# A change to a kernel

A Trainium2 kernel in Tile for eight cores. Each change is traced through the code before it is run; then its result is given, and at the end why.

## The inputs

From the reference program:

~~~python
kernel_name = 'mk_hybrid_d1_jaxref_r8_c20243'
~~~

The reference program's inputs, by name, type and shape, before any split over the cores:

~~~text
L0_attn_a_x: bfloat16 [4, 512, 256]
L0_attn_a_w_qkv: bfloat16 [256, 768]
L0_attn_a_w_out: bfloat16 [256, 256]
L0_attn_a_ln_scale: bfloat16 [16]
L0_attn_a_ln_bias: bfloat16 [16]
L0_attn_b_Wq: bfloat16 [256, 256]
L0_attn_b_Wk: bfloat16 [256, 256]
L0_attn_b_Wv: bfloat16 [256, 256]
L0_attn_b_Wo: bfloat16 [256, 256]
L0_ffn_router_w: bfloat16 [32, 256]
L0_ffn_expert_bias: bfloat16 [32]
L0_ffn_gate_w: bfloat16 [32, 128, 256]
L0_ffn_up_w: bfloat16 [32, 128, 256]
L0_ffn_down_w: bfloat16 [32, 256, 128]
L0_ffn_shared_gate_w: bfloat16 [128, 256]
L0_ffn_shared_up_w: bfloat16 [128, 256]
L0_ffn_shared_down_w: bfloat16 [256, 128]
~~~

## The kernel

This version passes the check below.

~~~python
import numpy as np
import ml_dtypes
import concourse.bass as bass
from concourse import mybir
F32 = mybir.dt.float32
F32R = mybir.dt.float32r
BF = mybir.dt.bfloat16
F16 = mybir.dt.float16
ALU = mybir.AluOpType
AF = mybir.ActivationFunctionType
AX = mybir.AxisListType
LAG = 6
SHIFT = 42.0
def input_shard_spec():
    return {"L0_attn_a_x": (("core_a", "core_b"), None, None)}
def _tables():
    t = {}
    inv = 1.0 / 10000.0 ** (np.arange(0, 16, 2, dtype=np.float64) / 16)
    dd = np.arange(128) % 16
    def table(tok):
        ang = inv[dd % 8][:, None] * tok[None, :]
        return np.concatenate([np.cos(ang), np.sin(ang) * np.where(dd < 8, 1.0, -1.0)[:, None]], 1).astype(np.float32)
    tok = np.zeros(512)
    r = np.arange(64)
    for kt in range(4):
        tok[kt * 128:kt * 128 + 64] = 2 * (64 * kt + r)
        tok[kt * 128 + 64:kt * 128 + 128] = 2 * (64 * kt + r) + 1
    t["csk"] = table(tok)
    q = np.zeros((2, 128, 576), np.float32)
    for c in range(2):
        q[c, :, :512] = table(2.0 * np.arange(256) + c)
        p = np.arange(128)[:, None]
        i = np.arange(64)[None, :]
        q[c, :, 512:] = np.where(p < 64, p <= i, (p - 64) <= i - 1 + c)
    t["csq"] = q
    blk = np.kron(np.eye(8), np.ones((16, 16)))
    C = np.eye(128) - blk / 16
    P = np.zeros((128, 128))
    for r_ in range(128):
        P[r_, r_ ^ 8] = 1
    con = np.zeros((128, 640), np.float32)
    con[:, 0:128] = C.T
    con[:, 128:256] = (C @ P).T
    con[:, 256:384] = blk / 16
    con[:, 384:512] = np.eye(128)
    for m in range(128):
        con[m, 512 + m // 32] = float(m % 32 == 16)
    t["con"] = con
    cb = np.zeros((128, 512 + 128 + 512 + 256 + 1), np.float32)
    cb[:, 0:128] = np.eye(128)
    cb[:, 128:256] = np.eye(128) - 1.0 / 256
    cb[:, 256:384] = -1.0 / 256
    cb[:, 384:512] = 1.0
    o = 640
    for half in range(2):
        for s in range(4):
            for d in range(16):
                cb[64 * half + 16 * s + d, o + 256 * half + 32 * s + d] = 1
                cb[64 * half + 16 * s + d, o + 256 * half + 128 + 32 * s + 16 + d] = 1
    o = 1152
    for half in range(2):
        for s in range(4):
            for d in range(16):
                cb[64 * half + 16 * s + d, o + 128 * half + 32 * s + d] = 1
                cb[64 * half + 16 * s + d, o + 128 * half + 32 * s + 16 + d] = 1
    cb[:, 1408] = -((np.arange(128) % 32) >= 16).astype(np.float32)
    t["cb"] = cb.astype(ml_dtypes.bfloat16)
    rep = np.zeros((16, 128), np.float32)
    for m in range(128):
        rep[m % 16, m] = 1
    t["rep"] = rep.astype(ml_dtypes.bfloat16)
    return t
def kernel(tc, ins, outs):
    nc = tc.nc
    T = _tables()
    D = {k: nc.inline_tensor(v, name="c_" + k) for k, v in T.items()}
    pid = nc.partition_id()
    with tc.tile_pool(name="sb", bufs=1) as sb, \
            tc.tile_pool(name="dr", bufs=1, space=bass.MemoryType.DRAM) as dr, \
            tc.tile_pool(name="ps", bufs=3, space=bass.MemoryType.PSUM) as ps, \
            tc.tile_pool(name="pm", bufs=2, space=bass.MemoryType.PSUM) as pm, \
            tc.manual_schedule(engines={mybir.EngineType.Activation}):
        _body(tc, nc, ins, outs[0], D, ins["L0_attn_a_x"], pid, sb, dr, ps, pm)
def _body(tc, nc, ins, out, D, x, pid, sb, dr, ps, pm):
    V, A, G, PE, SY = nc.vector, nc.scalar, nc.gpsimd, nc.tensor, nc.sync
    c = pid % 2
    EXPSET, SILUSET = "natural_log_exp_and_others", "silu_and_others"
    def big(dt=F32):
        return ps.tile([128, 1024 if dt == F32 else 2048], dt, name="big", tag="big")
    def med():
        return pm.tile([128, 512], F32, name="med", tag="med")
    def phase(name, **k):
        cm = tc.tile_pool(name=name, bufs=1, **k)
        return cm, cm.__enter__()
    A.preload_act_table_set(EXPSET)
    pa_cm, pa = phase("pa")
    xk = pa.tile([128, 4, 256], BF, name="xk")
    xv = x[0].rearrange("(k r two) d -> two r k d", r=64, two=2)
    SY.dma_start(out=xk[0:64], in_=xv[0])
    SY.dma_start(out=xk[64:128], in_=xv[1])
    wqkv = pa.tile([128, 2, 768], BF, name="wqkv")
    A.dma_start(out=wqkv[:], in_=ins["L0_attn_a_w_qkv"][:, :].rearrange("(c p) n -> p c n", p=128))
    cb = sb.tile([128, 1409], BF, name="cb")
    A.dma_start(out=cb[:], in_=D["cb"][:, :])
    con = sb.tile([128, 640], F32, name="con")
    A.dma_start(out=con[:], in_=D["con"][:, :])
    csk = pa.tile([128, 1024], F32, name="csk")
    SY.dma_start(out=csk[:], in_=D["csk"][:, :])
    xo = sb.tile([128, 2, 256], BF, name="xo")
    xov = x[0].rearrange("(t p two) d -> two p t d", p=128, two=2)
    SY.dma_start(out=xo[:], in_=xov[bass.ds(c, 1)].rearrange("o r k d -> (o r) k d"))
    csq = sb.tile([128, 576], F32, name="csq")
    SY.dma_start(out=csq[:], in_=D["csq"][bass.ds(c, 1)].rearrange("o p n -> (o p) n"))
    mk = csq[:, 512:576]
    rep = sb.tile([16, 128], BF, name="rep")
    A.dma_start(out=rep[:], in_=D["rep"][:, :])
    lnsb = sb.tile([16, 2], BF, name="lnsb")
    A.dma_start(out=lnsb[:, 0:1], in_=ins["L0_attn_a_ln_scale"][:].rearrange("(p o) -> p o", o=1))
    A.dma_start(out=lnsb[:, 1:2], in_=ins["L0_attn_a_ln_bias"][:].rearrange("(p o) -> p o", o=1))
    ebias = sb.tile([128, 32], BF, name="ebias")
    A.dma_start(out=ebias[:], in_=ins["L0_ffn_expert_bias"][:].partition_broadcast(128))
    woA = pa.tile([128, 4, 256], BF, name="woA")
    G.memset(woA[:], 0.0)
    wov = ins["L0_attn_a_w_out"][:, :].rearrange("(q s d) n -> s d q n", s=4, d=16)
    for s in range(4):
        SY.dma_start(out=woA[32 * s:32 * s + 16], in_=wov[s])
    identb = cb[:, 0:128]
    ident = con[:, 384:512]
    sel4 = con[:, 512:516]
    def tr(name, src, shape, pool=None):
        t = (pool or sb).tile(shape, BF, name=name)
        SY.dma_start_transpose(out=t[:], in_=src)
        return t
    rwT = tr("rwT", ins["L0_ffn_router_w"][:, :], [128, 2, 32])
    sgT = tr("sgT", ins["L0_ffn_shared_gate_w"][:, :], [128, 2, 128])
    suT = tr("suT", ins["L0_ffn_shared_up_w"][:, :], [128, 2, 128])
    sdT = tr("sdT", ins["L0_ffn_shared_down_w"][:, :], [128, 1, 256])
    dT = tr("dT", ins["L0_ffn_down_w"][:, :, :].rearrange("e d i -> (e d) i"), [128, 1, 8192], pa)
    gT = tr("gT", ins["L0_ffn_gate_w"][:, :, :].rearrange("e i d -> (e i) d"), [128, 2, 4096])
    uT = tr("uT", ins["L0_ffn_up_w"][:, :, :].rearrange("e i d -> (e i) d"), [128, 2, 4096])
    wqT = tr("wqT", ins["L0_attn_b_Wq"][:, :], [128, 2, 256], pa)
    wkT = tr("wkT", ins["L0_attn_b_Wk"][:, :], [128, 2, 256], pa)
    wvT = tr("wvT", ins["L0_attn_b_Wv"][:, :], [128, 2, 256])
    woT = tr("woT", ins["L0_attn_b_Wo"][:, :], [128, 2, 256], pa)
    eps = sb.tile([128, 1], F32, name="eps")
    V.memset(eps[:], 1e-5)
    zb = sb.tile([128, 512], BF, name="zb")
    V.memset(zb[:], 0.0)
    shift = sb.tile([128, 1], F32, name="shift")
    V.memset(shift[:], -SHIFT)
    o16 = sb.tile([128, 64], F32, name="o16")
    V.memset(o16[:], 1.0)
    wu = med()
    for i in range(8):
        PE.matmul(wu[:], zb[:, 0:128], zb[:], start=True, stop=True)
    Vz = sb.tile([128, 4, 4, 16, 32], F32R, name="Vz")
    for k in range(4):
        G.memset(Vz[:, k].bitcast(F32), 0.0)
    for k in range(4):
        for q in range(4):
            G.tensor_copy(out=Vz[:, k, q, 0:16:5, 16:32], in_=o16[:].rearrange("p (s d) -> p s d", d=16))
    st = pa.tile([128, 6, 6], F32, name="st")
    mv = pa.tile([128, 6, 2], F32, name="mv")
    ev = pa.tile([128, 6], F32, name="ev")
    evD = pa.tile([128, 6, 128], BF, name="evD")
    def stats(ks, src):
        for j, k in enumerate(ks):
            V.bn_stats(out=st[:, k], in_=src[:, j])
        for k in ks:
            V.bn_aggr(out=mv[:, k], in_=st[:, k])
        V.tensor_scalar(out=ev[:, ks[0]:ks[-1] + 1], in0=mv[:, ks[0]:ks[-1] + 1, 1], scalar1=1e-5, scalar2=1e-5, op0=ALU.add, op1=ALU.mult)
        for k in ks:
            V.tensor_scalar(out=evD[:, k], in0=identb, scalar1=ev[:, k:k + 1], scalar2=None, op0=ALU.mult)
    whi = pa.tile([128, 2, 768], BF, name="whi")
    wlo = pa.tile([128, 2, 768], BF, name="wlo")
    def centre(a, b):
        wc = big()
        for ch in range(2):
            for k in range(2):
                PE.matmul(wc[:, 512 * ch:512 * ch + b - a], cb[:, 128:256] if k == ch else cb[:, 256:384], wqkv[:, k, a:b], start=k == 0, stop=k == 1)
        for ch in range(2):
            A.copy(whi[:, ch, a:b], wc[:, 512 * ch:512 * ch + b - a])
        for ch in range(2):
            V.tensor_tensor(out=wlo[:, ch, a:b], in0=wc[:, 512 * ch:512 * ch + b - a], in1=whi[:, ch, a:b], op=ALU.subtract)
    centre(0, 512)
    xT = pa.tile([128, 2, 512], BF, name="xT")
    tp = big(BF)
    for ch in range(2):
        for k in range(4):
            PE.transpose(out=tp[:, 1024 * ch + 128 * k:1024 * ch + 128 * k + 128], in_=xk[:, k, 128 * ch:128 * ch + 128], identity=identb)
    for ch in range(2):
        A.copy(xT[:, ch], tp[:, 1024 * ch:1024 * ch + 512])
    xTq = pa.tile([128, 2, 256], BF, name="xTq")
    tq = big(BF)
    for ch in range(2):
        for k in range(2):
            PE.transpose(out=tq[:, 256 * ch + 128 * k:256 * ch + 128 * k + 128], in_=xo[:, k, 128 * ch:128 * ch + 128], identity=identb)
    A.copy(xTq[:], tq[:, 0:512].rearrange("p (c n) -> p c n", c=2))
    stats([0, 1, 2, 3], xk)
    stats([4, 5], xo)
    lps = med()
    PE.matmul(lps[:, 0:2], rep[:], lnsb[:], start=True, stop=True)
    lsb = sb.tile([128, 2], F32, name="lsb")
    V.tensor_copy(out=lsb[:], in_=lps[:, 0:2])
    Br = sb.tile([128, 128], F32R, name="Br")
    V.tensor_copy(out=Br[:], in_=con[:, 256:384])
    lnv = pa.tile([128, 4], F32, name="lnv")
    A.activation(out=lnv[:], in_=mv[:, 0:4, 1], func=AF.Ln, bias=eps[:])
    rs4 = pa.tile([128, 4], F32, name="rs4")
    A.activation(out=rs4[:], in_=lnv[:], func=AF.Exp, scale=-0.5)
    K2 = sb.tile([128, 4, 512], F16, name="K2")
    Qh = sb.tile([128, 4, 256], F16, name="Qh")
    Ql = sb.tile([128, 4, 256], F16, name="Ql")
    W2 = [(whi, 0), (whi, 1), (wlo, 0), (wlo, 1)]
    def chain(kind):
        a = big()
        c_ps = a[:, 512:1024]
        if kind == "q":
            for g in range(2):
                for n, (w, ch) in enumerate(W2):
                    PE.matmul(a[:, 256 * g:256 * g + 256], w[:, ch, 128 * g:128 * g + 128], xTq[:, ch], start=n == 0, stop=n == 3)
        else:
            g = int(kind[1])
            for n, (w, ch) in enumerate(W2):
                PE.matmul(a[:, 0:512], w[:, ch, 256 + 128 * g:384 + 128 * g], xT[:, ch], start=n == 0, stop=n == 3)
        t1 = pa.tile([128, 512], F32, name="t1", tag="t1", bufs=2)
        t2 = pa.tile([128, 512], F32, name="t2", tag="t2", bufs=2)
        for i, t in enumerate((t1, t2)):
            if kind == "q":
                tb = csq[:, 256 * i:256 * i + 256].unsqueeze(1).to_broadcast([128, 2, 256])
                V.tensor_tensor(out=t[:].rearrange("p (g n) -> p g n", g=2), in0=a[:, 0:512].rearrange("p (g n) -> p g n", g=2), in1=tb, op=ALU.mult)
            else:
                V.tensor_tensor(out=t[:], in0=a[:, 0:512], in1=csk[:, 512 * i:512 * i + 512], op=ALU.mult)
        PE.matmul(c_ps, con[:, 0:128], t1[:], start=True, stop=False)
        PE.matmul(c_ps, con[:, 128:256], t2[:], start=False, stop=True)
        return c_ps
    def chain2(kind, c_ps):
        sq = pa.tile([128, 512], F32R, name="sq", tag="sq", bufs=2)
        A.activation(out=sq[:], in_=c_ps, func=AF.Square)
        var = med()
        PE.matmul(var[:], Br[:], sq[:], start=True, stop=False)
        ones = cb[:, 384:512]
        if kind == "q":
            for g in range(2):
                for k in range(2):
                    PE.matmul(var[:, 256 * g + 128 * k:256 * g + 128 * k + 128], ones, evD[:, 4 + k], start=False, stop=(g == 1 and k == 1))
        else:
            for k in range(4):
                PE.matmul(var[:, 128 * k:128 * k + 128], ones, evD[:, k], start=False, stop=k == 3)
        lnt = pa.tile([128, 512], F32, name="lnt", tag="lnt", bufs=2)
        A.activation(out=lnt[:], in_=var[:], func=AF.Ln)
        A.activation(out=lnt[:], in_=lnt[:], func=AF.Exp, scale=-0.5)
        z = pa.tile([128, 512], F32, name="z", tag="z", bufs=2)
        V.tensor_tensor(out=z[:], in0=c_ps, in1=lnt[:], op=ALU.mult)
        V.tensor_scalar(out=z[:], in0=z[:], scalar1=lsb[:, 0:1], scalar2=lsb[:, 1:2], op0=ALU.mult, op1=ALU.add)
        zh = pa.tile([128, 512], F16, name="zh", tag="zh", bufs=2)
        zl = pa.tile([128, 512], F16, name="zl", tag="zl", bufs=2)
        V.tensor_copy(out=zh[:], in_=z[:])
        V.tensor_tensor(out=zl[:], in0=z[:], in1=zh[:], op=ALU.subtract)
        return zh, zl
    def spread(kind, zh, zl):
        if kind == "q":
            for q in range(4):
                g, half = q // 2, q % 2
                sd = cb[:, 1152 + 128 * half:1280 + 128 * half]
                p = big()
                PE.matmul(p[:, 0:256], sd, zh[:, 256 * g:256 * g + 256], start=True, stop=True)
                PE.matmul(p[:, 256:512], sd, zl[:, 256 * g:256 * g + 256], start=True, stop=True)
                V.tensor_copy(out=Qh[:, q], in_=p[:, 0:256])
                A.copy(Ql[:, q], p[:, 256:512])
        else:
            g = int(kind[1])
            for half in range(2):
                o = 640 + 256 * half
                p = big()
                PE.matmul(p[:, 0:512], cb[:, o:o + 128], zh[:], start=True, stop=False)
                PE.matmul(p[:, 0:512], cb[:, o + 128:o + 256], zl[:], start=False, stop=True)
                if half:
                    A.copy(K2[:, 2 * g + half], p[:, 0:512])
                else:
                    V.tensor_copy(out=K2[:, 2 * g + half], in_=p[:, 0:512])
    ck0 = chain("k0")
    cq = chain("q")
    zk0 = chain2("k0", ck0)
    ck1 = chain("k1")
    zq = chain2("q", cq)
    spread("k0", *zk0)
    zk1 = chain2("k1", ck1)
    spread("q", *zq)
    centre(512, 768)
    vps = big()
    for k in range(4):
        for n, (w, ch) in enumerate(W2):
            PE.matmul(vps[:, 256 * k:256 * k + 256], xT[:, ch, 128 * k:128 * k + 128], w[:, ch, 512:768], start=n == 0, stop=n == 3)
    for k in range(4):
        V.tensor_scalar(out=Vz[:, k, :, 0:16:5, 0:16], in0=vps[:, 256 * k:256 * k + 256].rearrange("p (q s d) -> p q s d", s=4, d=16),
                        scalar1=rs4[:, k:k + 1], scalar2=None, op0=ALU.mult)
    spread("k1", *zk1)
    woAf = sb.tile([128, 4, 256], F32R, name="woAf")
    G.tensor_copy(out=woAf[:], in_=woA[:])
    rw32 = sb.tile([128, 2, 32], F32, name="rw32")
    G.tensor_copy(out=rw32[:], in_=rwT[:])
    sd32 = sb.tile([128, 256], F32R, name="sd32")
    G.tensor_copy(out=sd32[:], in_=sdT[:, 0])
    d32 = sb.tile([128, 8192], F32R, name="d32")
    for j in range(8):
        G.tensor_copy(out=d32[:, 1024 * j:1024 * j + 1024], in_=dT[:, 0, 1024 * j:1024 * j + 1024])
    wq2 = sb.tile([128, 2, 4, 4, 2, 16], BF, name="wq2")
    wk2 = sb.tile([128, 2, 4, 4, 2, 16], BF, name="wk2")
    for w2, w in ((wq2, wqT), (wk2, wkT)):
        for ch in range(2):
            for j in range(2):
                G.tensor_copy(out=w2[:, ch, :, :, j, :], in_=w[:, ch].rearrange("p (q s d) -> p q s d", s=4, d=16))
    woq = big()
    woB = sb.tile([128, 4, 256], F32R, name="woB")
    for q in range(4):
        PE.matmul(woq[:, 256 * q:256 * q + 256], cb[:, 640 + 256 * (q % 2):768 + 256 * (q % 2)], woT[:, q // 2], start=True, stop=True)
    V.tensor_copy(out=woB[:].rearrange("p a b -> p (a b)"), in_=woq[:])
    pa_cm.__exit__(None, None, None)
    def attn_core(mode, wo, xin, wk):
        batches = [("X", 0), ("X", 1), ("Y", 0), ("X", 2), ("X", 3)]
        O = [med(), med()]
        for o in O:
            PE.matmul(o[:], zb[:, 0:128], zb[:], start=True, stop=False, skip_group_check=True)
        def oq(q):
            return O[q % 2][:, 256 * (q // 2):256 * (q // 2) + 256]
        tiles = {}
        def segs(b):
            kind, q = batches[b]
            if kind == "X":
                return [(q, 0, 0), (q, 1, 256), (q, 3, 448)]
            return [(qq, 2, 128 * qq) for qq in range(4)]
        def s_mm(b):
            tiles[b] = [big(), big()]
            for (q, kt, off) in segs(b):
                n = 256 - 64 * kt
                for ps_, Qt in enumerate((Qh, Ql)):
                    for s in range(4):
                        o = 512 * (s % 2) + off
                        PE.matmul(tiles[b][s // 2][:, o:o + n], K2[32 * s:32 * s + 32, q, 128 * kt:128 * kt + 128],
                                  Qt[32 * s:32 * s + 32, q, 64 * kt:256], start=ps_ == 0, stop=ps_ == 1)
        sm = {}
        def diag(t, kind):
            if kind == "X":
                return [(t[:].rearrange("p (h n) -> p h n", n=256)[:, :, 0:64], 4),
                        (t[:].rearrange("p (h n) -> p h n", n=512)[:, :, 448:512], 2)]
            return [(t[:].rearrange("p (h n) -> p h n", n=128)[:, :, 0:64], 8)]
        def elem(u):
            b = u // 2
            src = tiles[b][u % 2]
            s4 = wk.tile([128, 1024], F32R, name="s4", tag="s4", bufs=4)
            if mode == "A":
                s2 = wk.tile([128, 1024], F32, name="s2", tag="s2", bufs=4)
                A.activation(out=s2[:], in_=src[:], func=AF.Square)
                for dv, m in diag(s2, batches[b][0]):
                    G.tensor_tensor(out=dv, in0=dv, in1=mk.unsqueeze(1).to_broadcast([128, m, 64]), op=ALU.mult)
                V.tensor_tensor(out=s4[:], in0=s2[:], in1=s2[:], op=ALU.mult)
            else:
                A.activation(out=s4[:], in_=src[:], func=AF.Exp, scale=0.25, bias=shift[:])
                for dv, m in diag(s4, batches[b][0]):
                    V.scalar_tensor_tensor(out=dv, in0=dv, scalar=3e38, in1=mk.unsqueeze(1).to_broadcast([128, m, 64]), op0=ALU.min, op1=ALU.mult)
            sm[u] = s4
        def av(u):
            b = u // 2
            for s in (2 * (u % 2), 2 * (u % 2) + 1):
                for (q, kt, off) in segs(b):
                    n = 256 - 64 * kt
                    o = 512 * (s % 2) + off
                    PE.matmul(oq(q)[:, 64 * kt:256], Vz[:, kt, q, 4 * s:4 * s + 4, :].rearrange("p a b -> p (a b)"),
                              sm[u][:, o:o + n], start=False, stop=(u == 9 and s == 3 and kt == 3), skip_group_check=True)
        oT = wk.tile([128, 4, 256], F32R, name="oT")
        den = wk.tile([128, 4, 8], F32, name="den")
        rc = wk.tile([128, 4, 8], F32, name="rc")
        def post(q):
            osb = wk.tile([128, 256], F32, name="osb", tag="osb", bufs=4)
            A.copy(osb[:], oq(q))
            dn = big()
            for t in range(2):
                PE.matmul(dn[:, 4 * t:4 * t + 4], osb[:, 128 * t:128 * t + 128], sel4, start=True, stop=True)
            V.reciprocal(out=rc[:, q], in_=dn[:, 0:8])
            if mode == "B":
                V.tensor_copy(out=den[:, q], in_=dn[:, 0:8])
            rx = wk.tile([128, 8, 32], F32, name="rx", tag="rx", bufs=2)
            V.tensor_copy(out=rx[:], in_=rc[:, q].unsqueeze(2).to_broadcast([128, 8, 32]))
            for t in range(2):
                PE.matmul(dn[:, 512 + 128 * t:640 + 128 * t], rx[:, 4 * t:4 * t + 4].rearrange("p a b -> p (a b)"), ident, start=True, stop=True)
            V.tensor_tensor(out=oT[:, q], in0=osb[:], in1=dn[:, 512:768], op=ALU.mult)
        s_mm(0)
        for b in range(5):
            elem(2 * b)
            elem(2 * b + 1)
            if b == 3:
                post(0)
                post(1)
            if b == 4:
                post(2)
            if b < 4:
                s_mm(b + 1)
            av(2 * b)
            av(2 * b + 1)
        post(3)
        xr = sb.tile([128, 2, 256], F32, name="x1", tag="xr", bufs=2)
        pj = big()
        for t in range(2):
            for q in range(4):
                PE.matmul(pj[:, 512 * t:512 * t + 256], oT[:, q, 128 * t:128 * t + 128], wo[:, q], start=q == 0, stop=q == 3)
        for t in range(2):
            V.tensor_tensor(out=xr[:, t], in0=pj[:, 512 * t:512 * t + 256], in1=xin[:, t], op=ALU.add)
        return xr
    def layernorm(xin, nm):
        s_ = sb.tile([128, 2, 6], F32, name="st" + nm)
        m_ = sb.tile([128, 2, 2], F32, name="mv" + nm)
        l_ = sb.tile([128, 2], F32, name="l" + nm)
        xn = sb.tile([128, 2, 256], F32, name="xn" + nm, tag="xn")
        tp = big()
        for t in range(2):
            V.bn_stats(out=s_[:, t], in_=xin[:, t])
            V.bn_aggr(out=m_[:, t], in_=s_[:, t])
            A.activation(out=l_[:, t:t + 1], in_=m_[:, t, 1:2], func=AF.Ln, bias=eps[:])
            A.activation(out=l_[:, t:t + 1], in_=l_[:, t:t + 1], func=AF.Exp, scale=-0.5)
            V.tensor_scalar(out=xn[:, t], in0=xin[:, t], scalar1=m_[:, t, 0:1], scalar2=l_[:, t:t + 1], op0=ALU.subtract, op1=ALU.mult)
            for ch in range(2):
                PE.transpose(out=tp[:, 512 * t + 128 * ch:512 * t + 128 * ch + 128], in_=xn[:, t, 128 * ch:128 * ch + 128], identity=ident)
        return [tp[:, 512 * t:512 * t + 256].rearrange("p (c n) -> p c n", n=128) for t in range(2)]
    def ffn(xin, nm, pf):
        tps = layernorm(xin, nm)
        x32 = pf.tile([128, 2, 256], F32, name="x32")
        x16 = pf.tile([128, 2, 256], F16, name="x16")
        for t in range(2):
            A.copy(x16[:, :, 128 * t:128 * t + 128], tps[t])
            V.tensor_copy(out=x32[:, :, 128 * t:128 * t + 128], in_=tps[t])
        lg = med()
        for t in range(2):
            for ch in range(2):
                PE.matmul(lg[:, 32 * t:32 * t + 32], x32[:, ch, 128 * t:128 * t + 128], rw32[:, ch], start=ch == 0, stop=ch == 1)
        def s64(n):
            return pf.tile([128, 2, 32], F32, name=n)
        l = lg[:, 0:64].rearrange("p (t e) -> p t e", e=32)
        ab, e, l1, tt_, rl, sp, sc, se, pn = (s64(n) for n in ("ab", "e", "l1", "tt", "rl", "sp", "sc", "se", "pn"))
        A.activation(out=ab[:], in_=l, func=AF.Abs)
        A.activation(out=e[:], in_=ab[:], func=AF.Exp, scale=-1.0)
        A.activation(out=l1[:], in_=e[:], func=AF.Ln, bias=1.0)
        V.tensor_scalar(out=rl[:], in0=l, scalar1=0.0, scalar2=None, op0=ALU.max)
        V.tensor_scalar(out=tt_[:], in0=e[:], scalar1=-0.5, scalar2=1.0, op0=ALU.mult, op1=ALU.add)
        V.tensor_tensor(out=tt_[:], in0=tt_[:], in1=e[:], op=ALU.mult)
        V.tensor_tensor(out=tt_[:], in0=tt_[:], in1=l1[:], op=ALU.max)
        V.scalar_tensor_tensor(out=sp[:], in0=tt_[:], scalar=1e-12, in1=rl[:], op0=ALU.max, op1=ALU.add)
        A.activation(out=sp[:], in_=sp[:], func=AF.Ln)
        V.tensor_scalar(out=rl[:], in0=l, scalar1=27.6310211, scalar2=0.0, op0=ALU.add, op1=ALU.min)
        V.tensor_tensor(out=sp[:], in0=sp[:], in1=rl[:], op=ALU.add)
        A.activation(out=sc[:], in_=sp[:], func=AF.Exp, scale=0.5)
        A.preload_act_table_set(SILUSET)
        V.tensor_tensor(out=se[:], in0=sc[:], in1=ebias[:].unsqueeze(1).to_broadcast([128, 2, 32]), op=ALU.add)
        m8 = pf.tile([128, 2, 8], F32, name="m8")
        sm = pf.tile([128, 2], F32, name="sm")
        for t in range(2):
            V.max(out=m8[:, t], in_=se[:, t])
            V.scalar_tensor_tensor(out=pn[:, t], in0=se[:, t], scalar=m8[:, t, 3:4], in1=sc[:, t], op0=ALU.is_ge, op1=ALU.mult)
        V.tensor_reduce(out=sm[:], in_=pn[:], axis=AX.X, op=ALU.add)
        V.tensor_scalar(out=sm[:], in0=sm[:], scalar1=1e-20, scalar2=None, op0=ALU.add)
        V.reciprocal(out=sm[:], in_=sm[:])
        for t in range(2):
            V.tensor_scalar(out=pn[:, t], in0=pn[:, t], scalar1=sm[:, t:t + 1], scalar2=None, op0=ALU.mult)
        pT = med()
        for t in range(2):
            PE.transpose(out=pT[0:32, 128 * t:128 * t + 128], in_=pn[:, t], identity=ident)
        pT16 = pf.tile([32, 256], F16, name="pT16")
        V.tensor_copy(out=pT16[:], in_=pT[0:32, 0:256])
        pd = dr.tile([32, 256], F16, name="pd" + nm)
        SY.dma_start(out=pd[:], in_=pT16[:])
        pb = []
        for j in range(4):
            t = pf.tile([128, 8, 256], F16, name=f"pb{j}")
            SY.dma_start(out=t[:], in_=pd[8 * j:8 * j + 8, :].partition_broadcast(128))
            pb.append(t)
        y = [med(), med()]
        SU, Hs = {}, {}
        def gu(i):
            P = big()
            if i < 0:
                ws, n = [(sgT, suT, 0)], 256
            else:
                ws, n = [(gT, uT, 256 * i), (gT, uT, 256 * i + 128)], 512
            for b in range(2):
                for j, w in enumerate(ws):
                    for ch in range(2):
                        PE.matmul(P[:, 512 * b + 256 * j:512 * b + 256 * j + 256], w[b][:, ch, w[2]:w[2] + 128], x16[:, ch], start=ch == 0, stop=ch == 1)
            gc = pf.tile([128, 512], F32, name="gc", tag="gc", bufs=2)
            V.tensor_scalar(out=gc[:, 0:n], in0=P[:, 0:n], scalar1=7.0, scalar2=-7.0, op0=ALU.min, op1=ALU.max)
            uc = pf.tile([128, 512], F32, name="uc", tag="uc", bufs=LAG + 2)
            A.copy(uc[:, 0:n], P[:, 512:512 + n])
            sg = pf.tile([128, 512], F32, name="sg", tag="sg", bufs=LAG + 2)
            A.activation(out=sg[:, 0:n], in_=gc[:, 0:n], func=AF.Silu)
            V.tensor_scalar(out=uc[:, 0:n], in0=uc[:, 0:n], scalar1=7.0, scalar2=-7.0, op0=ALU.min, op1=ALU.max)
            SU[i] = (sg, uc)
        def mul(i):
            sg, uc = SU[i]
            n = 256 if i < 0 else 512
            if i >= 0:
                G.tensor_tensor(out=uc[:], in0=uc[:], in1=pb[i // 4][:, 2 * (i % 4):2 * (i % 4) + 2].rearrange("p a b -> p (a b)"), op=ALU.mult)
            h = pf.tile([128, 512], F32R, name="h", tag="h", bufs=3)
            V.tensor_tensor(out=h[:, 0:n], in0=sg[:, 0:n], in1=uc[:, 0:n], op=ALU.mult)
            Hs[i] = h
        def down(i):
            for j in range(1 if i < 0 else 2):
                rhs = sd32[:] if i < 0 else d32[:, 512 * i + 256 * j:512 * i + 256 * j + 256]
                for t in range(2):
                    PE.matmul(y[t][:, 0:256], Hs[i][:, 256 * j + 128 * t:256 * j + 128 * t + 128], rhs,
                              start=i < 0, stop=(i == 15 and j == 1))
        for i in range(-1, 16 + LAG):
            if i < 16:
                gu(i)
            if i == 1:
                mul(-1)
                down(-1)
            if i - LAG >= 0:
                mul(i - LAG)
                down(i - LAG)
        A.preload_act_table_set(EXPSET)
        xout = sb.tile([128, 2, 256], F32, name="xo" + nm, tag="xr", bufs=2)
        for t in range(2):
            V.tensor_tensor(out=xout[:, t], in0=y[t][:, 0:256], in1=xin[:, t], op=ALU.add)
        return xout
    cm, wk = phase("wa", reuse_waits="tile")
    x1 = attn_core("A", woAf, xo, wk)
    cm.__exit__(None, None, None)
    cm, pf = phase("f1", reuse_waits="tile")
    x2 = ffn(x1, "f1", pf)
    cm.__exit__(None, None, None)
    cm, wk = phase("wb", reuse_waits="tile")
    tps = layernorm(x2, "b")
    mine = wk.tile([128, 2, 2, 256], BF, name="mine")
    for t in range(2):
        A.copy(mine[:, 0, :, 128 * t:128 * t + 128], tps[t])
        V.tensor_tensor(out=mine[:, 1, :, 128 * t:128 * t + 128], in0=tps[t], in1=mine[:, 0, :, 128 * t:128 * t + 128], op=ALU.subtract)
    every = wk.tile([128, 8, 1024], BF, name="every")
    with tc.collective(replica_groups=[list(range(8))], shared_outs=[every[:]], sems=1) as cc:
        (recv,) = cc.sems
        cc.remote_dma_broadcast_einops(every[:], mine[:].rearrange("p a b c -> p (a b c)"), remote_sem=recv, repeat="R p f -> S p R f")
        cc.wait_inc(recv, 16, acquire=[every[:]])
    xb = wk.tile([128, 4, 4, 2, 64], BF, name="xb")
    V.tensor_copy(out=xb[:, :, :, 0, :], in_=mine[:].rearrange("p a b (k r) -> p (a b) k r", r=64))
    ev8 = every[:].rearrange("p (b o) f -> p b o f", o=2)[:, bass.ds(pid // 2, 1), bass.ds(1 - c, 1), :].rearrange("p b o (a k r) -> p (b o a) k r", k=4, r=64)
    V.tensor_copy(out=xb[:, :, :, 1, :], in_=ev8)
    xbk = xb[:].rearrange("p a k s r -> p a (k s r)")
    for q in range(4):
        qp = big()
        for n in range(4):
            PE.matmul(qp[:, 0:256], wq2[:, n % 2, q].rearrange("p s j d -> p (s j d)"), mine[:, n // 2, n % 2], start=n == 0, stop=n == 3)
        A.copy(Qh[:, q], qp[:, 0:256])
        V.tensor_tensor(out=Ql[:, q], in0=qp[:, 0:256], in1=Qh[:, q], op=ALU.subtract)
    nmk = sb.tile([128, 1], F32, name="nmk")
    V.tensor_copy(out=nmk[:], in_=cb[:, 1408:1409])
    for q in range(4):
        kp = big()
        for n in range(4):
            PE.matmul(kp[:, 0:512], wk2[:, n % 2, q].rearrange("p s j d -> p (s j d)"), xbk[:, n], start=n == 0, stop=n == 3)
        A.copy(K2[:, q], kp[:, 0:512])
        V.scalar_tensor_tensor(out=K2[:, q], in0=K2[:, q], scalar=nmk[:], in1=kp[:, 0:512], op0=ALU.mult, op1=ALU.add)
    vp = big()
    for k in range(4):
        for n in range(4):
            PE.matmul(vp[:, 256 * k:256 * k + 256], xbk[:, n, 128 * k:128 * k + 128], wvT[:, n % 2], start=n == 0, stop=n == 3)
    for k in range(4):
        V.tensor_copy(out=Vz[:, k, :, 0:16:5, 0:16], in_=vp[:, 256 * k:256 * k + 256].rearrange("p (q s d) -> p q s d", s=4, d=16))
    x3 = attn_core("B", woB, x2, wk)
    cm.__exit__(None, None, None)
    cm, pf = phase("f2", reuse_waits="tile")
    x4 = ffn(x3, "f2", pf)
    cm.__exit__(None, None, None)
    cm, pf = phase("fin", reuse_waits="tile")
    yb = pf.tile([128, 512], BF, name="yb")
    V.tensor_copy(out=yb[:], in_=x4[:].rearrange("p a b -> p (a b)"))
    fin = pf.tile([128, 8, 512], BF, name="fin")
    with tc.collective(replica_groups=[list(range(8))], shared_outs=[fin[:]], sems=1) as cc:
        (recv,) = cc.sems
        cc.remote_dma_broadcast_einops(fin[:], yb[:], remote_sem=recv, repeat="R p f -> S p R f")
        cc.wait_inc(recv, 16, acquire=[fin[:]])
    for r in range(8):
        ov = out[r // 2].rearrange("(t p two) d -> two p t d", p=128, two=2)[r % 2]
        SY.dma_start(out=ov, in_=fin[:, r].rearrange("p (t d) -> p t d", d=256))
    cm.__exit__(None, None, None)
~~~

## The check

Each version is built for the chip and then run in the instruction-level simulator with its race detector on. The run must end, and the outputs must be finite and agree with the reference within bounds. A version can fail by a data race, a semaphore race, a deadlock, NaN or inf, wrong values, a read of memory that it has not written, or a refusal by the build. The simulator fills memory that was never written with NaN and refuses most reads of bytes that still belong to an earlier tile. Tile gives a tile its slot at its first write; tiles of one tag take their slots in the order in which the code first writes them, while other ready work may be reordered; a deadlock over slots is found when the kernel is built.

## Change 1, to the kernel above

~~~diff
--- before.py
+++ after.py
@@ -92,38 +92,39 @@
     def phase(name, **k):
         cm = tc.tile_pool(name=name, bufs=1, **k)
         return cm, cm.__enter__()
+    pd_cm, pdt = phase("pd")
+    pa_cm, pa = phase("pa")
+    cb = sb.tile([128, 512], BF, name="cb")
+    A.dma_start(out=cb[:], in_=D["cb"][:, 0:512])
+    wqkv = pa.tile([128, 2, 768], BF, name="wqkv")
+    A.dma_start(out=wqkv[:], in_=ins["L0_attn_a_w_qkv"][:, :].rearrange("(c p) n -> p c n", p=128))
     A.preload_act_table_set(EXPSET)
-    pa_cm, pa = phase("pa")
     xk = pa.tile([128, 4, 256], BF, name="xk")
     xv = x[0].rearrange("(k r two) d -> two r k d", r=64, two=2)
     SY.dma_start(out=xk[0:64], in_=xv[0])
     SY.dma_start(out=xk[64:128], in_=xv[1])
-    wqkv = pa.tile([128, 2, 768], BF, name="wqkv")
-    A.dma_start(out=wqkv[:], in_=ins["L0_attn_a_w_qkv"][:, :].rearrange("(c p) n -> p c n", p=128))
-    cb = sb.tile([128, 1409], BF, name="cb")
-    A.dma_start(out=cb[:], in_=D["cb"][:, :])
-    con = sb.tile([128, 640], F32, name="con")
-    A.dma_start(out=con[:], in_=D["con"][:, :])
+    xo = sb.tile([128, 2, 256], BF, name="xo")
+    xov = x[0].rearrange("(t p two) d -> two p t d", p=128, two=2)
     csk = pa.tile([128, 1024], F32, name="csk")
     SY.dma_start(out=csk[:], in_=D["csk"][:, :])
-    xo = sb.tile([128, 2, 256], BF, name="xo")
-    xov = x[0].rearrange("(t p two) d -> two p t d", p=128, two=2)
     SY.dma_start(out=xo[:], in_=xov[bass.ds(c, 1)].rearrange("o r k d -> (o r) k d"))
+    con = sb.tile([128, 516], F32, name="con")
+    SY.dma_start(out=con[:], in_=D["con"][:, 0:516])
     csq = sb.tile([128, 576], F32, name="csq")
     SY.dma_start(out=csq[:], in_=D["csq"][bass.ds(c, 1)].rearrange("o p n -> (o p) n"))
     mk = csq[:, 512:576]
+    cbs = sb.tile([128, 897], BF, name="cbs")
+    SY.dma_start(out=cbs[:], in_=D["cb"][:, 512:1409])
     rep = sb.tile([16, 128], BF, name="rep")
-    A.dma_start(out=rep[:], in_=D["rep"][:, :])
+    SY.dma_start(out=rep[:], in_=D["rep"][:, :])
     lnsb = sb.tile([16, 2], BF, name="lnsb")
-    A.dma_start(out=lnsb[:, 0:1], in_=ins["L0_attn_a_ln_scale"][:].rearrange("(p o) -> p o", o=1))
-    A.dma_start(out=lnsb[:, 1:2], in_=ins["L0_attn_a_ln_bias"][:].rearrange("(p o) -> p o", o=1))
+    SY.dma_start(out=lnsb[:, 0:1], in_=ins["L0_attn_a_ln_scale"][:].rearrange("(p o) -> p o", o=1))
+    SY.dma_start(out=lnsb[:, 1:2], in_=ins["L0_attn_a_ln_bias"][:].rearrange("(p o) -> p o", o=1))
     ebias = sb.tile([128, 32], BF, name="ebias")
-    A.dma_start(out=ebias[:], in_=ins["L0_ffn_expert_bias"][:].partition_broadcast(128))
-    woA = pa.tile([128, 4, 256], BF, name="woA")
-    G.memset(woA[:], 0.0)
+    woA = pdt.tile([128, 4, 256], BF, name="woA")
     wov = ins["L0_attn_a_w_out"][:, :].rearrange("(q s d) n -> s d q n", s=4, d=16)
-    for s in range(4):
-        SY.dma_start(out=woA[32 * s:32 * s + 16], in_=wov[s])
+    sd4 = cbs[:, 128:640]
+    sd2 = cbs[:, 640:896]
     identb = cb[:, 0:128]
     ident = con[:, 384:512]
     sel4 = con[:, 512:516]
@@ -135,27 +136,33 @@
     sgT = tr("sgT", ins["L0_ffn_shared_gate_w"][:, :], [128, 2, 128])
     suT = tr("suT", ins["L0_ffn_shared_up_w"][:, :], [128, 2, 128])
     sdT = tr("sdT", ins["L0_ffn_shared_down_w"][:, :], [128, 1, 256])
-    dT = tr("dT", ins["L0_ffn_down_w"][:, :, :].rearrange("e d i -> (e d) i"), [128, 1, 8192], pa)
+    SY.dma_start(out=ebias[:], in_=ins["L0_ffn_expert_bias"][:].partition_broadcast(128))
+    for j in range(4):
+        SY.dma_start(out=woA[32 * j:32 * j + 16], in_=wov[j])
+    dT = tr("dT", ins["L0_ffn_down_w"][:, :, :].rearrange("e d i -> (e d) i"), [128, 1, 8192], pdt)
     gT = tr("gT", ins["L0_ffn_gate_w"][:, :, :].rearrange("e i d -> (e i) d"), [128, 2, 4096])
     uT = tr("uT", ins["L0_ffn_up_w"][:, :, :].rearrange("e i d -> (e i) d"), [128, 2, 4096])
-    wqT = tr("wqT", ins["L0_attn_b_Wq"][:, :], [128, 2, 256], pa)
-    wkT = tr("wkT", ins["L0_attn_b_Wk"][:, :], [128, 2, 256], pa)
+    wqT = tr("wqT", ins["L0_attn_b_Wq"][:, :], [128, 2, 256])
+    wkT = tr("wkT", ins["L0_attn_b_Wk"][:, :], [128, 2, 256])
     wvT = tr("wvT", ins["L0_attn_b_Wv"][:, :], [128, 2, 256])
-    woT = tr("woT", ins["L0_attn_b_Wo"][:, :], [128, 2, 256], pa)
+    woT = tr("woT", ins["L0_attn_b_Wo"][:, :], [128, 2, 256])
     eps = sb.tile([128, 1], F32, name="eps")
     V.memset(eps[:], 1e-5)
     zb = sb.tile([128, 512], BF, name="zb")
     V.memset(zb[:], 0.0)
+    Vb = sb.tile([128, 4, 16, 32], F16, name="Vb")
+    mkB = sb.tile([128, 64], BF, name="mkB")
     shift = sb.tile([128, 1], F32, name="shift")
     V.memset(shift[:], -SHIFT)
     o16 = sb.tile([128, 64], F32, name="o16")
     V.memset(o16[:], 1.0)
     wu = med()
-    for i in range(8):
+    for i in range(11):
         PE.matmul(wu[:], zb[:, 0:128], zb[:], start=True, stop=True)
     Vz = sb.tile([128, 4, 4, 16, 32], F32R, name="Vz")
     for k in range(4):
         G.memset(Vz[:, k].bitcast(F32), 0.0)
+    G.memset(woA[:], 0.0)
     for k in range(4):
         for q in range(4):
             G.tensor_copy(out=Vz[:, k, q, 0:16:5, 16:32], in_=o16[:].rearrange("p (s d) -> p s d", d=16))
@@ -202,8 +209,8 @@
     PE.matmul(lps[:, 0:2], rep[:], lnsb[:], start=True, stop=True)
     lsb = sb.tile([128, 2], F32, name="lsb")
     V.tensor_copy(out=lsb[:], in_=lps[:, 0:2])
-    Br = sb.tile([128, 128], F32R, name="Br")
-    V.tensor_copy(out=Br[:], in_=con[:, 256:384])
+    Cr = sb.tile([128, 384], F32R, name="Cr")
+    V.tensor_copy(out=Cr[:], in_=con[:, 0:384])
     lnv = pa.tile([128, 4], F32, name="lnv")
     A.activation(out=lnv[:], in_=mv[:, 0:4, 1], func=AF.Ln, bias=eps[:])
     rs4 = pa.tile([128, 4], F32, name="rs4")
@@ -223,22 +230,22 @@
             g = int(kind[1])
             for n, (w, ch) in enumerate(W2):
                 PE.matmul(a[:, 0:512], w[:, ch, 256 + 128 * g:384 + 128 * g], xT[:, ch], start=n == 0, stop=n == 3)
-        t1 = pa.tile([128, 512], F32, name="t1", tag="t1", bufs=2)
-        t2 = pa.tile([128, 512], F32, name="t2", tag="t2", bufs=2)
+        t1 = pa.tile([128, 512], F32R, name="t1", tag="t1", bufs=2)
+        t2 = pa.tile([128, 512], F32R, name="t2", tag="t2", bufs=2)
         for i, t in enumerate((t1, t2)):
             if kind == "q":
                 tb = csq[:, 256 * i:256 * i + 256].unsqueeze(1).to_broadcast([128, 2, 256])
                 V.tensor_tensor(out=t[:].rearrange("p (g n) -> p g n", g=2), in0=a[:, 0:512].rearrange("p (g n) -> p g n", g=2), in1=tb, op=ALU.mult)
             else:
                 V.tensor_tensor(out=t[:], in0=a[:, 0:512], in1=csk[:, 512 * i:512 * i + 512], op=ALU.mult)
-        PE.matmul(c_ps, con[:, 0:128], t1[:], start=True, stop=False)
-        PE.matmul(c_ps, con[:, 128:256], t2[:], start=False, stop=True)
+        PE.matmul(c_ps, Cr[:, 0:128], t1[:], start=True, stop=False)
+        PE.matmul(c_ps, Cr[:, 128:256], t2[:], start=False, stop=True)
         return c_ps
     def chain2(kind, c_ps):
         sq = pa.tile([128, 512], F32R, name="sq", tag="sq", bufs=2)
         A.activation(out=sq[:], in_=c_ps, func=AF.Square)
         var = med()
-        PE.matmul(var[:], Br[:], sq[:], start=True, stop=False)
+        PE.matmul(var[:], Cr[:, 256:384], sq[:], start=True, stop=False)
         ones = cb[:, 384:512]
         if kind == "q":
             for g in range(2):
@@ -251,30 +258,29 @@
         A.activation(out=lnt[:], in_=var[:], func=AF.Ln)
         A.activation(out=lnt[:], in_=lnt[:], func=AF.Exp, scale=-0.5)
         z = pa.tile([128, 512], F32, name="z", tag="z", bufs=2)
-        V.tensor_tensor(out=z[:], in0=c_ps, in1=lnt[:], op=ALU.mult)
-        V.tensor_scalar(out=z[:], in0=z[:], scalar1=lsb[:, 0:1], scalar2=lsb[:, 1:2], op0=ALU.mult, op1=ALU.add)
+        V.scalar_tensor_tensor(out=z[:], in0=c_ps, scalar=lsb[:, 0:1], in1=lnt[:], op0=ALU.mult, op1=ALU.mult)
         zh = pa.tile([128, 512], F16, name="zh", tag="zh", bufs=2)
         zl = pa.tile([128, 512], F16, name="zl", tag="zl", bufs=2)
-        V.tensor_copy(out=zh[:], in_=z[:])
-        V.tensor_tensor(out=zl[:], in0=z[:], in1=zh[:], op=ALU.subtract)
+        A.activation(out=zh[:], in_=z[:], func=AF.Identity, bias=lsb[:, 1:2])
+        V.scalar_tensor_tensor(out=zl[:], in0=z[:], scalar=lsb[:, 1:2], in1=zh[:], op0=ALU.add, op1=ALU.subtract)
         return zh, zl
     def spread(kind, zh, zl):
         if kind == "q":
-            for q in range(4):
-                g, half = q // 2, q % 2
-                sd = cb[:, 1152 + 128 * half:1280 + 128 * half]
+            for g in range(2):
                 p = big()
-                PE.matmul(p[:, 0:256], sd, zh[:, 256 * g:256 * g + 256], start=True, stop=True)
-                PE.matmul(p[:, 256:512], sd, zl[:, 256 * g:256 * g + 256], start=True, stop=True)
-                V.tensor_copy(out=Qh[:, q], in_=p[:, 0:256])
-                A.copy(Ql[:, q], p[:, 256:512])
+                for half in range(2):
+                    sd = sd2[:, 128 * half:128 * half + 128]
+                    PE.matmul(p[:, 256 * half:256 * half + 256], sd, zh[:, 256 * g:256 * g + 256], start=True, stop=True)
+                    PE.matmul(p[:, 512 + 256 * half:768 + 256 * half], sd, zl[:, 256 * g:256 * g + 256], start=True, stop=True)
+                V.tensor_copy(out=Qh[:, 2 * g:2 * g + 2].rearrange("p a b -> p (a b)"), in_=p[:, 0:512])
+                A.copy(Ql[:, 2 * g:2 * g + 2].rearrange("p a b -> p (a b)"), p[:, 512:1024])
         else:
             g = int(kind[1])
             for half in range(2):
-                o = 640 + 256 * half
+                o = 256 * half
                 p = big()
-                PE.matmul(p[:, 0:512], cb[:, o:o + 128], zh[:], start=True, stop=False)
-                PE.matmul(p[:, 0:512], cb[:, o + 128:o + 256], zl[:], start=False, stop=True)
+                PE.matmul(p[:, 0:512], sd4[:, o:o + 128], zh[:], start=True, stop=False)
+                PE.matmul(p[:, 0:512], sd4[:, o + 128:o + 256], zl[:], start=False, stop=True)
                 if half:
                     A.copy(K2[:, 2 * g + half], p[:, 0:512])
                 else:
@@ -305,17 +311,6 @@
     d32 = sb.tile([128, 8192], F32R, name="d32")
     for j in range(8):
         G.tensor_copy(out=d32[:, 1024 * j:1024 * j + 1024], in_=dT[:, 0, 1024 * j:1024 * j + 1024])
-    wq2 = sb.tile([128, 2, 4, 4, 2, 16], BF, name="wq2")
-    wk2 = sb.tile([128, 2, 4, 4, 2, 16], BF, name="wk2")
-    for w2, w in ((wq2, wqT), (wk2, wkT)):
-        for ch in range(2):
-            for j in range(2):
-                G.tensor_copy(out=w2[:, ch, :, :, j, :], in_=w[:, ch].rearrange("p (q s d) -> p q s d", s=4, d=16))
-    woq = big()
-    woB = sb.tile([128, 4, 256], F32R, name="woB")
-    for q in range(4):
-        PE.matmul(woq[:, 256 * q:256 * q + 256], cb[:, 640 + 256 * (q % 2):768 + 256 * (q % 2)], woT[:, q // 2], start=True, stop=True)
-    V.tensor_copy(out=woB[:].rearrange("p a b -> p (a b)"), in_=woq[:])
     pa_cm.__exit__(None, None, None)
     def attn_core(mode, wo, xin, wk):
         batches = [("X", 0), ("X", 1), ("Y", 0), ("X", 2), ("X", 3)]
@@ -348,7 +343,7 @@
         def elem(u):
             b = u // 2
             src = tiles[b][u % 2]
-            s4 = wk.tile([128, 1024], F32R, name="s4", tag="s4", bufs=4)
+            s4 = wk.tile([128, 1024], F32R if mode == "A" else BF, name="s4", tag="s4", bufs=4)
             if mode == "A":
                 s2 = wk.tile([128, 1024], F32, name="s2", tag="s2", bufs=4)
                 A.activation(out=s2[:], in_=src[:], func=AF.Square)
@@ -358,10 +353,20 @@
             else:
                 A.activation(out=s4[:], in_=src[:], func=AF.Exp, scale=0.25, bias=shift[:])
                 for dv, m in diag(s4, batches[b][0]):
-                    V.scalar_tensor_tensor(out=dv, in0=dv, scalar=3e38, in1=mk.unsqueeze(1).to_broadcast([128, m, 64]), op0=ALU.min, op1=ALU.mult)
+                    V.tensor_tensor(out=dv, in0=dv, in1=mkB[:].unsqueeze(1).to_broadcast([128, m, 64]), op=ALU.min)
             sm[u] = s4
         def av(u):
             b = u // 2
+            if mode == "B":
+                if u % 2 == 0:
+                    return
+                for (q, kt, off) in segs(b):
+                    n = 256 - 64 * kt
+                    for s in range(4):
+                        o = 512 * (s % 2) + off
+                        PE.matmul(oq(q)[32 * s:32 * s + 32, 64 * kt:256], Vb[:, kt, 4 * q + s], sm[u - 1 + s // 2][:, o:o + n],
+                                  start=False, stop=(u == 9 and kt == 3), skip_group_check=True)
+                return
             for s in (2 * (u % 2), 2 * (u % 2) + 1):
                 for (q, kt, off) in segs(b):
                     n = 256 - 64 * kt
@@ -524,8 +529,20 @@
     cm, wk = phase("wa", reuse_waits="tile")
     x1 = attn_core("A", woAf, xo, wk)
     cm.__exit__(None, None, None)
+    pd_cm.__exit__(None, None, None)
     cm, pf = phase("f1", reuse_waits="tile")
     x2 = ffn(x1, "f1", pf)
+    wq2 = sb.tile([128, 2, 4, 4, 2, 16], BF, name="wq2")
+    wk2 = sb.tile([128, 2, 4, 4, 2, 16], BF, name="wk2")
+    for w2, w in ((wq2, wqT), (wk2, wkT)):
+        for ch in range(2):
+            for j in range(2):
+                G.tensor_copy(out=w2[:, ch, :, :, j, :], in_=w[:, ch].rearrange("p (q s d) -> p q s d", s=4, d=16))
+    woq = big()
+    woB = sb.tile([128, 4, 256], F32R, name="woB")
+    for q in range(4):
+        PE.matmul(woq[:, 256 * q:256 * q + 256], sd4[:, 256 * (q % 2):128 + 256 * (q % 2)], woT[:, q // 2], start=True, stop=True)
+    V.tensor_copy(out=woB[:].rearrange("p a b -> p (a b)"), in_=woq[:])
     cm.__exit__(None, None, None)
     cm, wk = phase("wb", reuse_waits="tile")
     tps = layernorm(x2, "b")
@@ -549,8 +566,10 @@
             PE.matmul(qp[:, 0:256], wq2[:, n % 2, q].rearrange("p s j d -> p (s j d)"), mine[:, n // 2, n % 2], start=n == 0, stop=n == 3)
         A.copy(Qh[:, q], qp[:, 0:256])
         V.tensor_tensor(out=Ql[:, q], in0=qp[:, 0:256], in1=Qh[:, q], op=ALU.subtract)
+    G.memset(Vb[:], 1.0)
+    G.tensor_scalar(out=mkB[:], in0=mk, scalar1=3e38, scalar2=None, op0=ALU.mult)
     nmk = sb.tile([128, 1], F32, name="nmk")
-    V.tensor_copy(out=nmk[:], in_=cb[:, 1408:1409])
+    V.tensor_copy(out=nmk[:], in_=cbs[:, 896:897])
     for q in range(4):
         kp = big()
         for n in range(4):
@@ -562,7 +581,7 @@
         for n in range(4):
             PE.matmul(vp[:, 256 * k:256 * k + 256], xbk[:, n, 128 * k:128 * k + 128], wvT[:, n % 2], start=n == 0, stop=n == 3)
     for k in range(4):
-        V.tensor_copy(out=Vz[:, k, :, 0:16:5, 0:16], in_=vp[:, 256 * k:256 * k + 256].rearrange("p (q s d) -> p q s d", s=4, d=16))
+        V.tensor_copy(out=Vb[:, k, :, 0:16], in_=vp[:, 256 * k:256 * k + 256].rearrange("p (h d) -> p h d", d=16))
     x3 = attn_core("B", woB, x2, wk)
     cm.__exit__(None, None, None)
     cm, pf = phase("f2", reuse_waits="tile")
~~~

### Trace

1. Hunks in order.
   - Loads: pool `pd` opens outside `pa`. `cb` shrinks to 512 columns and `cbs` takes columns 512:1409. `con` shrinks to 516 columns. Several loads move from ACT to SP. `woA` moves to `pdt` and loses the memset beside it.
   - Transposes: the four `woA` DMAs follow `sdT`. `dT` goes to `pdt`; `wqT`, `wkT`, `woT` go to `sb`.
   - Constants: `Vb` and `mkB` are new, there are 11 warm-up matmuls, and `G.memset(woA[:], 0.0)` now follows the `Vz` memsets.
   - chain/chain2/spread: `Cr` replaces `Br`; `t1`, `t2` become F32R; the bias moves to ACT; the q spread uses two PSUM tiles instead of four.
   - `wq2`, `wk2`, `woB` are built after the first `ffn`.
   - Mode B: `s4` is BF, the mask is a min, and `av` uses column tiles of `Vb`.

2. Split constants. `cbs[:, j]` is old column 512+j. `sd4 = cbs[:, 128:640]` is old 640:1152 and `sd2 = cbs[:, 640:896]` is old 1152:1408. `cbs[:, 896:897]` is old 1408, the `nmk` column. In `woq`, q=1 reads `sd4[:, 256:384]`, old 896:1024, which equals the former `cb[:, 896:1024]`. `con` is read up to column 516 (`sel4`), and `cb` up to 512 (`ones`). All in bounds and written by DMA before use.

3. Normalisation. Before, z = c·r·scale + bias, zh = f16(z), zl = z − zh. Now z = c·r·scale, `zh` is `AF.Identity` with `bias=lsb[:, 1:2]`, and `zl` is (z + bias) − zh. Same quantities. The `scalar_tensor_tensor` has one PSUM tensor, `c_ps`; `lnt` is in SBUF. This respects the limit of one PSUM tensor input for VectorE in the Trainium skill's "PSUM — Partial Sum Buffer". `Cr` columns 0:128, 128:256 and 256:384 match `con`'s three blocks, and both it and `t1`/`t2` are written as F32R by VectorE.

4. The q spread. For g=0, half=0, zh goes to p 0:256 and zl to 512:768; for half=1, 256:512 and 768:1024. The copies fill Qh and Ql rows 0:2; g=1 fills rows 2:4. Old q was 2g+half, so the order agrees. Does a second `start=True` in the same bank spoil the first half? That clears bits and not data, and each group is a single finished matmul. Closed.

5. Mode B. `mkB` is 0 or about 3e38, within bf16 range. min(exp, 0) = 0 and min(exp, 3e38) caps an inf, as the old line did. GpSimd writes `mkB` from SBUF, so no PSUM rule is met. `Vb` is first all ones, then columns 0:16 receive V for head h = 4q+s. `sel4` picks row 32s+16, which holds the ones sum.
   - `av(0)` returns; `av(1)` reads `sm[0]` for s=0,1 and `sm[1]` for s=2,3. Middle trip u=5 reads `sm[4]` and `sm[5]` with n=128 at offsets 128·qq; last trip u=9 reads `sm[8]` and `sm[9]`. Columns `512 * (s % 2) + off` match `s_mm`.
   - Output `oq(q)[32 * s:32 * s + 32]` is a 32-row column tile. All K=128 rows are used, so the row-tile collision does not arise. The banks were opened by a zero matmul over all 128 partitions, so the later adds accumulate.
   - `s4` has 4 slots and a pair is consumed each batch. No slot cycle appears.

6. Pools. Opens are pd, pa; closes are pa, wa, pd, f1, which nests. `G.tensor_copy(out=woAf[:], in_=woA[:])` and the `d32` copies are issued before `pd` closes. `wqT`, `wkT`, `woT` live in `sb`, so the late `wq2`/`wk2`/`woq` reads find them.

7. Space. `sb`, padded to 32 bytes per partition, is 148,128: `Vz`, `d32` 65,536; `gT`, `uT` 32,768; `Vb`, K2, `woAf`, `woB`, xr, and the four Wq/Wk/Wv/Wo transposes 24,576; Qh, Ql, `wq2`, `wk2`, xn 10,240; `cb`, `cbs`, `con`, `csq`, `Cr`, `xo`, `zb`, `sd32` 11,840; the smaller tiles 3,168.
   - `pa` is about 44,900 and `pd` 18,432: about 211,460.
   - f1: `pb` 16,384, uc and sg 32,768, h 6,144, gc 4,096, the rest 5,984, in all 65,376. With `sb`: 213,504.
   - 208 KiB is 212,992. If every `sb` tag is counted at once, f1 stands 512 bytes above; without padding, and leaving out `sb` tiles first made after f1, it is about ten bytes below. The Trainium skill's SBUF page gives usable space only as approximately 208 KiB, and the pool layout is not printed. This remains a possible refusal, not a certain one.

8. `woA`. Before, `G.memset(woA[:], 0.0)` preceded the four DMAs. Now the order of the writes in the code is:
   - `SY.dma_start(out=woA[32 * j:32 * j + 16], in_=wov[j])`, j = 0..3: partitions 0:16, 32:48, 64:80, 96:112;
   - after the transposes and the `Vz` memsets, `G.memset(woA[:], 0.0)` over all 128 partitions and all four q;
   - `G.tensor_copy(out=woAf[:], in_=woA[:])`.
   
   Could the memset still run first, since it has no input? Its bytes overlap each DMA's destination. Tile records write-after-write dependencies in traced order, so the memset waits for all four DMAs. Only ACT is manually scheduled, and no line marks these accesses unordered. So there is no race: the weights land first and are then overwritten.
   
   Is `woA` written again? No other line writes it. `woAf` is therefore zero everywhere.

9. Consequence. `x1 = attn_core("A", woAf, xo, wk)` forms `pj` as oT times `wo[:, q]`. Each of the four matmuls per t has a zero right operand, so `pj` = 0 for finite oT, and `xr[:, t]` = `xin[:, t]`. The whole first attention output is lost and x1 = `xo`. Layernorm, routing, both FFNs and attention B then run on the wrong residual. Nothing here becomes NaN: zero is a written value and the denominators are untouched.

10. Other moved accesses. `ebias` is DMA-written before the first `ffn`. `Vb`'s memset and V copies overlap and are ordered in the right direction, ones first. `mkB` is written before `attn_core("B")`. ACT's new order, `cb` and `wqkv` DMAs before the table preload, waits on nothing later.

11. Weighing. The certain fault is the late `G.memset(woA[:], 0.0)`: on every schedule that keeps the traced write order it erases the first attention's output projection. Everything stays finite and the run ends, with values missing a full residual term. The f1 space total is the one fault that could come earlier, but its excess hangs on a few hundred bytes and an approximate limit. Forecast: finite outputs that disagree with the reference.

Verdict before the run: it gives wrong values (chance of passing: 3 in 100).

### Result

The version was refused by the build.

~~~text
ValueError: Not enough space for pool "f1" with 63.84375 kb per partition, max_allocated=0 in MemoryType.SB. There was 63.1875 kb per partition left
Pool allocated at kernel.py:108
~~~

## Trying a fix

Step 7 found it: "f1" needs 63.84375 kb (65,376 bytes), while `sb` leaves 63.1875 kb, 672 bytes short. `Vz` now serves only attention A, so its 32,768 bytes belong in `pd`. Step 8's memset must also precede the four `woA` DMAs.

~~~diff
--- before.py
+++ after.py
@@ -123,4 +123,5 @@
     ebias = sb.tile([128, 32], BF, name="ebias")
     woA = pdt.tile([128, 4, 256], BF, name="woA")
+    G.memset(woA[:], 0.0)
     wov = ins["L0_attn_a_w_out"][:, :].rearrange("(q s d) n -> s d q n", s=4, d=16)
     sd4 = cbs[:, 128:640]
@@ -160,8 +161,7 @@
     for i in range(11):
         PE.matmul(wu[:], zb[:, 0:128], zb[:], start=True, stop=True)
-    Vz = sb.tile([128, 4, 4, 16, 32], F32R, name="Vz")
+    Vz = pdt.tile([128, 4, 4, 16, 32], F32R, name="Vz")
     for k in range(4):
         G.memset(Vz[:, k].bitcast(F32), 0.0)
-    G.memset(woA[:], 0.0)
     for k in range(4):
         for q in range(4):
~~~

Moving `Vz` leaves the totals of `pd` with `pa` and with `wa` unchanged, and gives f1 and f2 95.1875 kb. `pd` closes after the last read of `Vz`, and later tiles on its bytes wait for those reads. The early memset keeps the projection weights. The remaining risk is in what the refusal hid: F32R rotation products, bf16 exponentials in mode B with f16 values, and the column-tile accumulation. Chance of passing: 82 in 100.

The patched version passed the check.

The run confirms that the patched version builds and agrees with the reference; it was not run on a chip. The patch cures the space fault. Of the change it takes back only the late place of the `woA` memset. The memset's move was not tested alone. "leaves the totals of `pd` with `pa` and with `wa` unchanged" holds only with `sb` counted in: `pd` itself grows by 32,768 bytes.

## Why change 1 failed

All pools open together must fit in one partition. That rule comes from the refusal itself. Before the change, `sb` at 140,288 bytes plus f1's 65,376 made 205,664, which fitted even with `Vz` in `sb`. The change grew `sb` by 7,840: `Vb` 4,096, `mkB` 128, the three transposes 3,072 and `Cr` over `Br` 1,024, less 480 for `con`.

On a chip. The build refuses this version, so no program exists and nothing reaches a chip.

The trace in hindsight. Step 7 went wrong in its finding, not in its total for f1. It reached 213,504 against 212,992, then closed with "This remains a possible refusal, not a certain one". Its ten-bytes-below variant dropped the padding and left out `sb` tiles first made after f1. Yet `sb` is one pool that stays open throughout, so all its tags count, padded. Even the full 208 KiB was then 512 bytes short, which was visible before the run.

The refusal implies 160 bytes more in use than step 7 counted; the printed lines do not say what holds them.

Step 11 ranked the value fault first, though a build refusal comes before any value. Steps 8 and 9 follow from the traced write order, but no run showed that fault: the first version was refused, and the patched version has the memset ahead of the DMAs.

To carry over. When a change adds tiles to a pool that stays open throughout, add that pool's padded tags to each phase pool together with every other pool open at that time, and treat a total above the stated limit as the forecast before any fault in values.
